# A change to a kernel

A Trainium2 kernel in raw Bass. Each change is traced through the code before it is run; then its result is given, and at the end why.

## The inputs

From the reference program:

~~~python
kernel_name = 'mk_adj_resnorm_d1_adj_r2_083a4a'
_drawn_inputs = setup_inputs
def setup_inputs(seed: int=0):
    np.random.seed(seed)
    _w = jnp.asarray
    def _rec_inputs():
        import jax
        import jax.numpy as jnp
        _gk = jax.random.key(seed)
        x = -0.001547 + 1.001 * jax.random.normal(jax.random.fold_in(_gk, 1), (1354, 64), jnp.float32)
        _w = (1.0 + jnp.arange(1354, dtype=jnp.float32)) ** (-0.5)
        _w = _w / _w.mean()
        _pij = jnp.clip(0.0014771 * _w[:, None] * _w[None, :], 0.0, 1.0)
        _a = jax.random.uniform(jax.random.fold_in(_gk, 2), (1354, 1354)) < _pij
        _a = jnp.logical_or(_a, jnp.eye(1354, dtype=bool))
        _af = _a.astype(jnp.float32)
        _af = _af * jax.random.uniform(jax.random.fold_in(_gk, 3), (1354, 1354), jnp.float32, 0.05, 1)
        adj = _af
        return (x, adj)
    x, adj = _rec_inputs()
    def _L0_gnn_setup():
        import jax, jax.numpy as jnp
        import numpy as np
        def _laplacian(A):
            d = jnp.sum(A, axis=-1)
            dinv = 1.0 / jnp.sqrt(d)
            return A * dinv[:, None] * dinv[None, :]
        def _poly(A, theta):
            t = jax.nn.sigmoid(theta)
            N = A.shape[-1]
            P = jnp.eye(N, dtype=A.dtype)
            seg = P
            for i in range(theta.shape[0]):
                seg = seg @ A
                P = P + seg * t[i]
            return P
        key = jax.random.key(seed)
        k1, k2, k3, k4 = jax.random.split(key, 4)
        N, DIN, DOUT, K_CHEB = (2048, 64, 64, 2)
        return {'x': jax.random.normal(k1, (N, DIN), dtype=jnp.float32), 'A': jax.random.uniform(k2, (N, N), dtype=jnp.float32), 'theta': jax.random.normal(k3, (K_CHEB,), dtype=jnp.float32), 'W': jax.random.normal(k4, (DOUT, DIN), dtype=jnp.float32) / np.float32(np.sqrt(DIN)), 'b': jnp.zeros((DOUT,), dtype=jnp.float32), 'k': 4}
    _L0_gnn_all = _L0_gnn_setup()
    _L0_gnn_in = {k: v for k, v in _L0_gnn_all.items() if k in ('theta', 'W', 'b')}
    del _L0_gnn_all
    return {'x': x, 'adj': adj, 'L0_gnn_theta': _L0_gnn_in['theta'], 'L0_gnn_W': _L0_gnn_in['W'], 'L0_gnn_b': _L0_gnn_in['b']}
def setup_inputs(seed=0):
    import zlib
    import numpy as np
    out = dict(_drawn_inputs(seed))
    spreads = {'L0_gnn_b': (0.0, 0.1)}
    factors = {'L0_gnn_theta': 64.0}
    for name, (base, spread) in spreads.items():
        noise = np.random.default_rng([zlib.crc32(name.encode()), seed]).standard_normal(out[name].shape)
        drawn = base * np.exp(spread * noise) if base else spread * noise
        out[name] = jnp.asarray(drawn.astype(out[name].dtype))
    for name, factor in factors.items():
        out[name] = (out[name] * factor).astype(out[name].dtype)
    return out
~~~

## The kernel

This version passes the check below. Parts that the changes do not touch are left out, as marked.

~~~python
import concourse.bass as bass
import concourse.mybir as mybir
from contextlib import ExitStack
def program(nc, x, adj, adj_tail, adj_t, pairs, first, xw_t, bias, tail_diags, out):
    f32, f32r, u32 = mybir.dt.float32, mybir.dt.float32r, mybir.dt.uint32
    ALU = mybir.AluOpType
    ACT = mybir.ActivationFunctionType
    AX = mybir.AxisListType
    N, C = x.shape
    TOP = 4
    EPS = 1e-5
    T = (N + 127) // 128
    LAST = N - 128 * (T - 1)
    KW = T - 1
    X, Y = KW, KW + 1
    K = KW + 2
    LO_FROM = {X: 64, Y: 96}
    NPAD = 128 * T
    BANK = 512
    CHUNKS = [(c, min(BANK, N - c)) for c in range(0, N, BANK)]
    SET = BANK * len(CHUNKS)
    FINAL = 3
    ENDING = 128
    CUT = FINAL * 128
    LAST_CHUNKS = [(N - BANK, BANK), (CUT, N - CUT - BANK), (ENDING, CUT - ENDING), (0, ENDING)]
    LAST_BANKS = [0, 1, 2, 7]
    RING = 4
    LOADS = K + T + T - RING
    QS = 4
    GS = 3
# ... lines 31 to 47 stand in the diff
        def sem(name):
            return ctx.enter_context(nc.semaphore(name))
# ... lines 50 to 57 stand in the diff
        h = sb("h", [128, T, C])
        keep = sb("keep", [128, PICKED + 132 + 2 * LAST])
        top = sb("top", [128, T, 8])
        top_at = sb("top_at", [128, T, 8], u32)
        coef = sb("coef", [128, T, TOP])
        t_gate = sb("t_gate", [128, 2])
        rowsum = sb("rowsum", [128, K])
        part_sum = sb("part_sum", [128, 3])
        rinv_k = sb("rinv_k", [128, K])
        t0_diag = sb("t0_diag", [128, 128])
# ... lines 68 to 79 left out
        stats = sb("stats", [128, 6])
        mean_var = sb("mean_var", [128, T, 2])
        eps = sb("eps", [128, 1])
        std = sb("std", [128, T])
        rstd = sb("rstd", [128, T])
        late_top = sb("late_top", [128, 8])
        early_up = sb("early_up", [128, TOP])
        beats = sb("beats", [128, TOP])
        winners = sb("winners", [128, 8])
        plain = sb("plain", [128, 2])
        at_raw = at_flat[:, :].rearrange("p (b k i) -> p b k i", b=2, k=K)
        pair_raw = at_flat[:, :].rearrange("p (k b i) -> p k b i", k=K, b=2)
        picked = keep[:, 0:PICKED].rearrange("p (s j c) -> p s j c", s=GS, j=TOP)
        first_pair = keep[:, PICKED - 256:PICKED].rearrange("p (b i) -> p b i", b=2)
        ident = keep[:, PICKED:PICKED + 128]
        th_sb = keep[:, PICKED + 128:PICKED + 130]
        tail_mask = keep[:, PICKED + 130:PICKED + 132]
        tail_diag = keep[:, PICKED + 132:PICKED + 132 + 2 * LAST]
        xt_sb = q[:, 0, 0:XW]
        wt_sb = q[:, 0, XW:XW + C]
        bias_sb = q[:, 1, C:2 * C]
        y_sb = q[:, 3, 0:T * C]
        ps = ctx.enter_context(nc.psum_tensor("ps", [128, 8 * BANK], f32))
# ... lines 103 to 118 stand in the diff
        a_in = [sem(f"a_in{i}") for i in range(RING)]
        half_in = [sem(f"half_in{i}") for i in range(2)]
        pair_in = [sem(f"pair_in{k}") for k in range(K)]
        third_in = [sem(f"third_in{k}") for k in range(K)]
        at_in = [sem(f"at_in{i}") for i in range(2)]
        first_in, bias_in, x_in, xw_in, const_in = (
            sem("first_in"), sem("bias_in"), sem("x_in"), sem("xw_in"), sem("const_in"))
        y_mm, y_copied, y_out = sem("y_mm"), sem("y_copied"), sem("y_out")
        warm_ready = sem("warm_ready")
        gate_ready, cleared, t0_ready, h_init = sem("gate_ready"), sem("cleared"), sem("t0_ready"), sem("h_init")
        part_ready, part_summed, first_sum, hi_full = (
            sem("part_ready"), sem("part_summed"), sem("first_sum"), sem("hi_full"))
        first_hi = sem("first_hi")
        rinv_ready, scale_ready = sem("rinv_ready"), sem("scale_ready")
        lo_full, tail_ready = sem("lo_full"), sem("tail_ready")
        diag_sum, diag_hi, y_masked, y_ready = sem("diag_sum"), sem("diag_hi"), sem("y_masked"), sem("y_ready")
        pair_hi, pair_lo, third_scaled, third_hi = (
            sem("pair_hi"), sem("pair_lo"), sem("third_scaled"), sem("third_hi"))
        diag_scaled, diag_in, at_scaled = sem("diag_scaled"), sem("diag_in"), sem("at_scaled")
        masked = sem("masked")
        hi_head, hi_tail = sem("hi_head"), sem("hi_tail")
        lo_head, lo_tail = sem("lo_head"), sem("lo_tail")
        steps_done = sem("steps_done")
        degree_ready = sem("degree_ready")
        sqrt_ready, newton, vec_ready, turned, vec_out, vec_in = (
            sem("sqrt_ready"), sem("newton"), sem("vec_ready"), sem("turned"), sem("vec_out"), sem("vec_in"))
        a_used, dots_done, summed = sem("a_used"), sem("dots_done"), sem("summed")
        tile_done, evacuated, chunk_done = sem("tile_done"), sem("evacuated"), sem("chunk_done")
        scaled, diag_added, maxed, ranked, coef_ready, parts = (
            sem("scaled"), sem("diag_added"), sem("maxed"), sem("ranked"), sem("coef_ready"), sem("parts"))
        gathered = [sem(f"gathered{i}") for i in range(GS)]
        last_picked = [sem(f"last_picked{j}") for j in range(TOP)]
        early_turned, compared, turned_t, final_in, weight_in, kept_in, final_done = (
# ... lines 152 to 164 stand in the diff
            return 16 * sum(ring_slot(j) == s for j in range(1, n + 1)) + (16 if split else 0)
        def loads_of(k):
            return k // RING + (1 if k % RING else 0)
        @block.sync
        def _(sp):
            def load_a(n):
                if n >= K + T:
                    sp.wait_ge(a_used, T + 1 + n - K - T)
                elif n >= K + RING:
                    sp.wait_ge(a_used, n - K - RING + 1)
                elif n >= RING:
                    sp.wait_ge(lo_full, n - RING + 1)
                if n >= K:
                    k = n - K if n < K + T else LOADS - 1 - n
                    src = adj[k * 128:k * 128 + rows(k), :]
                elif n >= KW:
                    src = adj_tail[(n - KW) * 128:(n - KW + 1) * 128, :]
# ... lines 182 to 184 left out
                if n == K + T - 1:
                    sp.dma_start(a_ring[0:EVEN, s, :], src[0:EVEN, :]).then_inc(a_in[s], 16)
                    sp.dma_start(a_ring[EVEN:LAST, s, :], src[EVEN:LAST, :]).then_inc(a_in[s], 16)
                else:
                    sp.dma_start(a_ring[0:src.shape[0], s, :], src).then_inc(a_in[s], 16)
            def load_pair(k):
                sp.dma_start(at_flat[:, 256 * k:256 * k + 256], pairs[k]).then_inc(pair_in[k], 16)
            def load_third(k):
                if k == Y:
                    sp.wait_ge(y_ready, 1)
                elif k:
                    if k > 1:
                        sp.wait_ge(pair_hi, k - 1)
                    if k < KW:
                        sp.wait_ge(pair_lo, k + 1)
# ... lines 200 to 206 stand in the diff
                    sp.dma_start(vec_dram[i].rearrange("(t g c) -> g t c", g=4, c=32)[g],
                                 in_rows[32 * g:32 * g + T, :]).then_inc(vec_out, 16)
                sp.wait_ge(vec_out, 64 * (i + 1))
                if i:
                    sp.wait_ge(dots_done, i)
                sp.dma_start(row_vec[:, :], vec_dram[i][0:N].partition_broadcast(128)).then_inc(vec_in, 16)
            sp.dma_start(a_ring[:, 0, 0:HALF], adj[0:128, 0:HALF]).then_inc(half_in[0], 16)
            sp.dma_start(a_ring[:, 0, HALF:N], adj[0:128, HALF:N]).then_inc(half_in[1], 16)
            sp.dma_start(q[:, 0, 0:XW + C], xw_t).then_inc(xw_in, 16)
# ... lines 216 to 218 left out
            sp.dma_start(tail_diag, tail_diags).then_inc(const_in, 16)
# ... lines 220 to 230 left out
            spread(1)
            for n in range(K + T, LOADS):
                load_a(n)
            spread(2)
            sp.wait_ge(y_out, 64)
            sp.wait_ge(dots_done, 2)
            sp.dma_start(y_keep.rearrange("p (t c) -> p t c", c=C),
                         y_dram[0:CUT, :].rearrange("(t p) c -> p t c", p=128)).then_inc(kept_in, 16)
# ... lines 239 to 250 stand in the diff
            def high(k):
                act.wait_ge(a_in[k % RING], 16 * loads_of(k))
                nc.scalar.activation(b_hi[:, k, :], a_ring[:, k % RING, :], ACT.Copy,
                                     accum_out=rowsum[:, k:k + 1]).then_inc(hi_full, 1)
            def pair_high(k):
                act.wait_ge(pair_in[k], 16)
                act.wait_ge(scale_ready, k + 1)
                nc.scalar.activation(at_hi[:, :, k, :], pair_raw[:, k, :, :], ACT.Copy,
                                     scale=b_scale[:, k:k + 1]).then_inc(pair_hi, 1)
# ... lines 260 to 262 left out
            for i, part in enumerate((slice(0, HALF), slice(HALF, EIGHTH))):
                act.wait_ge(half_in[i], 16)
                nc.scalar.activation(b_hi[:, 0, part], a_ring[:, 0, part], ACT.Copy,
                                     accum_out=part_sum[:, i:i + 1]).then_inc(part_ready, 1)
            act.wait_ge(first_in, 16)
            nc.scalar.activation(t_gate[:, :], th_sb, ACT.Sigmoid).then_inc(gate_ready, 1)
            nc.scalar.activation(b_hi[:, 0, EIGHTH:N], a_ring[:, 0, EIGHTH:N], ACT.Copy).then_inc(part_ready, 1)
            for k in range(1, K):
                high(k)
                if k > 1:
                    pair_high(k)
            def root(i):
                act.wait_ge(vec_ready, 3 * i + 1)
# ... lines 276 to 282 stand in the diff
                    if k not in diagonal_blocks(m):
                        nc.scalar.activation(at_raw[:, m % 2, k, :], at_raw[:, m % 2, k, :], ACT.Copy,
# ... lines 285 to 290 stand in the diff
                    act.wait_ge(diag_in, m)
                    nc.scalar.activation(at_hi[:, b, 0:HEAD, :], at_raw[:, b, 0:HEAD, :], ACT.Copy).then_inc(hi_head, 1)
                    nc.scalar.activation(at_hi[:, b, HEAD:K, :], at_raw[:, b, HEAD:K, :], ACT.Copy).then_inc(hi_tail, 1)
                if m == 3:
                    root(1)
                if m == 0:
                    act.wait_ge(newton, 4)
                if m == 1:
                    act.wait_ge(h_init, 1)
                if m == 3:
# ... lines 301 to 319 stand in the diff
            nc.scalar.activation(final_t, final_t_ps, ACT.Copy).then_inc(final_in, 1)
# ... lines 321 to 331 stand in the diff
                for c, cw in chunks:
                    mm = nc.tensor.matmul(ps[:, m * SET + c:m * SET + c + cw], left[:, m, k, :],
                                          right[:, k, c:c + cw], start=start, stop=stop)
                return mm
            def y_products():
                pe.wait_ge(xw_in, 16)
                for i in range(T - Y_SPLIT):
                    for side in range(2):
                        m = side * Y_SPLIT + i
                        if side or m < Y_SPLIT:
                            p = slice(side * C, side * C + C)
                            mm = nc.tensor.matmul(y_ps[side][0:rows(m), i * C:i * C + C],
                                                  xt_sb[p, i * 128:i * 128 + rows(m)], wt_sb[p, :],
                                                  start=True, stop=True)
                mm.then_inc(y_mm, 1)
            pe.wait_ge(warm_ready, 1)
            for n in range(WARM):
                nc.tensor.matmul(ps[:, 2 * SET:2 * SET + BANK], warm[:, 0:128], warm[:, 128:128 + BANK],
# ... lines 350 to 380 left out
            for m in range(2):
                for k in range(KW - 1, K):
                    if m == 0:
                        pe.wait_ge(pair_hi, k - 1)
                        pe.wait_ge(lo_full, k + 1)
                        if k < KW:
                            pe.wait_ge(pair_lo, k + 1)
                        if k == Y:
                            pe.wait_ge(y_ready, 1)
                    mm = product(m, k, at_hi, b_hi, stop=(k == K - 1))
                    if k < KW:
                        product(m, k, at_hi, b_lo)
                        mm = product(m, k, at_lo, b_hi)
                    if k == K - 1:
                        mm.then_inc(tile_done, 1)
                    elif m == 0:
                        mm.then_inc(steps_done, 1)
            def products(k):
                return [(at_hi, b_hi), (at_hi, b_lo), (at_lo, b_hi)] if k < KW else [(at_hi, b_hi)]
            def step(b, w, k, base, chunks=CHUNKS):
                for n, (left, right) in enumerate(products(k)):
                    for c, cw in chunks:
# ... lines 403 to 409 stand in the diff
                        if k == 0:
                            pe.wait_ge(lo_head, 2 * i + (b + 1))
                        if k == HEAD:
# ... lines 413 to 428 stand in the diff
                    nc.tensor.matmul(ps[:, 2 * SET:2 * SET + BANK], at_hi[:, 0, 0, :], b_hi[:, 0, 0:BANK],
                                     start=True, stop=True)
            pe.wait_ge(evacuated, T - 1)
            pe.wait_ge(scaled, T + 2)
            turn_final(final, final_t_ps, range(ENDING // 128, FINAL))
            fill(2)
            pe.wait_ge(scaled, T + 3)
            turn_final(final, final_t_ps, range(ENDING // 128))
            fill(3)
            pe.wait_ge(compared, 2)
            turn_final(rest, rest_t_ps, range(FINAL))
# ... lines 440 to 451 stand in the diff
        def _(dve):
# ... lines 453 to 459 stand in the diff
                nc.vector.reciprocal(rinv_k[:, k:k + 1], rowsum[:, k:k + 1]).then_inc(rinv_ready, 1)
                dve.wait_ge(rinv_ready, k + 1)
            def scale_of(k):
                nc.vector.tensor_tensor(b_scale[:, k:k + 1], rinv_k[:, k:k + 1], t_gate[:, 1:2],
                                        ALU.mult).then_inc(scale_ready, 1)
            def low(k):
                p = slice(LO_FROM.get(k, 0), 128)
                lo = b_lo[:, k, :] if k < KW else b_hi[p, k, :]
                nc.vector.tensor_tensor(lo, a_ring[p, k % RING, :], b_hi[p, k, :].bitcast(f32),
                                        ALU.subtract).then_inc(lo_full, 1)
            def pair_low(k, raw, halves=slice(0, 2)):
# ... lines 471 to 474 left out
                return nc.vector.scalar_tensor_tensor(at_lo[:, halves, k, :], raw[:, halves, :], b_scale[:, k:k + 1],
                                                      at_hi[:, halves, k, :].bitcast(f32), ALU.mult, ALU.subtract)
            def other_high(k, raw):
                nc.vector.tensor_scalar(at_hi[:, 1 - k, k, :], raw[:, 1 - k, :], rinv_k[:, k:k + 1], t_gate[:, 1:2],
                                        ALU.mult, ALU.mult).then_inc(first_hi, 1)
            def diagonal_half(m, raw):
# ... lines 481 to 571 left out
            nc.vector.tensor_tensor(h[:, 0:T - 1, :], h[:, 0:T - 1, :],
                                    bias_sb.unsqueeze(1).broadcast_to([128, T - 1, C]), ALU.add)
            nc.vector.tensor_tensor(h[0:LAST, T - 1, :], h[0:LAST, T - 1, :], bias_sb[0:LAST, :],
                                    ALU.add).then_inc(h_init, 1)
            dots(0)
            nc.vector.tensor_tensor(u[:, :], dot[:, :], rinv[:, :], ALU.mult).then_inc(dots_done, 1)
            dve.wait_ge(dots_done, 1)
            nc.vector.tensor_scalar(work[:, 1, :], u[:, :], t_gate[:, 1:2], None, ALU.mult).then_inc(summed, 1)
            dve.wait_ge(summed, 1)
            turn(1, nc.vector.scalar_tensor_tensor(to_rows[:, 0:T], d[:, :], t_gate[:, 0:1], work[:, 1, :],
                                                   ALU.mult, ALU.add))
            dots(1)
            nc.vector.tensor_tensor(deg2[:, :], dot[:, :], d[:, :], ALU.mult).then_inc(dots_done, 1)
            dve.wait_ge(dots_done, 2)
            nc.vector.tensor_scalar(deg2[:, :], deg2[:, :], 1.0, None, ALU.add).then_inc(summed, 1)
            dve.wait_ge(summed, 2)
            inverse_root(1, deg2[:, :], e[:, :])
# ... lines 589 to 656 stand in the diff
                dve.wait_ge(coef_ready, m + 1)
                for j in range(first, TOP):
                    if j > first:
# ... lines 660 to 686 stand in the diff
                    mix(m - 1)
# ... lines 688 to 693 stand in the diff
            scale_part(0)
            normalise(0, 0, T - 2)
            scale_part(1)
            rank_early()
            mix(T - 2)
            normalise(1, T - 2, T - 1)
            scale_part(2)
# ... lines 701 to 705 left out
        def _(pool):
            def masked_y(y_raw, y_half, ready, count):
                pool.tensor_scalar(y_raw, y_raw, tail_mask[:, 1:2], None, ALU.mult).then_inc(masked, 1)
                pool.tensor_scalar(y_half, y_half.bitcast(f32), tail_mask[:, 0:1], None, ALU.mult).then_inc(masked, 1)
                pool.wait_ge(masked, 2 * count)
                pool.tensor_tensor(y_half, y_half.bitcast(f32), y_raw, ALU.add).then_inc(*ready)
            def third_parts(k):
                raw = pair_raw[:, k, 0, :]
# ... lines 714 to 716 left out
                else:
                    pool.wait_ge(tile_done, 1)
                pool.tensor_scalar(raw, raw, b_scale[:, k:k + 1], None, ALU.mult).then_inc(third_scaled, 1)
                if k == 2:
                    pool.wait_ge(third_scaled, 3)
                    pool.tensor_tensor(raw, raw, t0_diag[:, :], ALU.add).then_inc(third_scaled, 1)
                pool.wait_ge(third_scaled, k + (1 if k < 2 else 2))
                pool.tensor_copy(at_hi[:, 0, k, :], raw).then_inc(third_hi, 1)
                if k == X:
                    return
                pool.wait_ge(third_hi, k + 1)
                if k < KW:
                    lo = pool.tensor_tensor(at_lo[:, 0, k, :], raw, at_hi[:, 0, k, :].bitcast(f32), ALU.subtract)
                    if k == HEAD - 1:
                        lo.then_inc(lo_head, 1)
                else:
                    masked_y(raw, at_hi[:, 0, Y, :], (lo_tail, 1), 1)
            def diagonal_of(m):
                raw = at_raw[:, m % 2, :, :]
                pool.wait_ge(at_in[m % 2], 16 * ((m - 1) // 2))
# ... lines 737 to 745 stand in the diff
                    pool.tensor_tensor(raw[:, X:K, 0:LAST], raw[:, X:K, 0:LAST],
                                       tail_diag.rearrange("p (s i) -> p s i", s=2), ALU.add).then_inc(diag_in, 1)
            def low_half(m):
                b = m % 2
                pool.wait_ge(hi_head, m - 2)
                pool.tensor_tensor(at_lo[:, b, 0:HEAD, :], at_raw[:, b, 0:HEAD, :],
                                   at_hi[:, b, 0:HEAD, :].bitcast(f32), ALU.subtract).then_inc(lo_head, 1)
                pool.wait_ge(hi_tail, m - 2)
                pool.tensor_tensor(at_lo[:, b, HEAD:KW, :], at_raw[:, b, HEAD:KW, :],
                                   at_hi[:, b, HEAD:KW, :].bitcast(f32), ALU.subtract)
                masked_y(at_raw[:, b, Y, :], at_hi[:, b, Y, :], (lo_tail, 1), m - 1)
            def gather(m):
# ... lines 758 to 768 stand in the diff
            for k in range(K):
                if k == 3:
                    pool.dma_start(bias_sb, bias.partition_broadcast(128)).then_inc(bias_in, 16)
                    pool.dma_start(h[:, 0:T - 1, :], x[0:(T - 1) * 128, :].rearrange("(t p) c -> p t c", p=128)
                                   ).then_inc(x_in, 16)
                    pool.dma_start(h[0:LAST, T - 1, :], x[(T - 1) * 128:N, :]).then_inc(x_in, 16)
                if k == 5:
                    pool.wait_ge(const_in, 16)
                    pool.tensor_scalar(tail_diag, tail_diag, t_gate[:, 0:1], None, ALU.mult).then_inc(tail_ready, 1)
                if k == 6:
                    pool.wait_ge(y_copied, 1)
                    pool.dma_start(y_dram[0:(T - 1) * 128, :].rearrange("(t p) c -> p t c", p=128),
                                   y_sb[:, 0:(T - 1) * C].rearrange("p (t c) -> p t c", c=C)).then_inc(y_out, 16)
                    pool.dma_start(y_dram[(T - 1) * 128:N, :], y_sb[0:LAST, (T - 1) * C:]).then_inc(y_out, 16)
                    pool.dma_start(y_right_dram[0:(T - 1 - FINAL) * 128, :].rearrange("(t p) c -> p t c", p=128),
                                   y_sb[:, FINAL * C:(T - 1) * C].rearrange("p (t c) -> p t c", c=C)).then_inc(y_out, 16)
                    pool.dma_start(y_right_dram[(T - 1 - FINAL) * 128:N - CUT, :], y_sb[0:LAST, (T - 1) * C:]).then_inc(y_out, 16)
# ... lines 786 to 800 left out
def _tail_rows(n):
    import numpy as _np
    whole = n // 128 * 128
    rest = _np.arange(whole + 64, n)
# ... lines 805 to 809 left out
    at = 64
    for at, kind in ((64, (1, 0)), (64 + len(rest), (-1, 1)), (96, (1, 0))):
# ... lines 812 to 814 left out
_SHAPE = (1354, 64)
def kernel(**inputs):
# ... lines 817 to 823 left out
    whole, tiles = n // 128, (n + 127) // 128
    tail, mask = _tail_rows(n)
    adj_t = _np.zeros((tiles, 128, whole + 2, 128), adj.dtype)
    steps = _np.concatenate([_np.arange(whole * 128), tail]).reshape(whole + 2, 128)
    for m in range(tiles):
        part = adj[m * 128:(m + 1) * 128]
# ... lines 830 to 847 left out
    for name, a in laid_out.items():
        a = _np.ascontiguousarray(a)
        arrays[f"in_{name}"] = a
        args.append(nc.dram_tensor(f"in_{name}", a.shape, _mybir.dt.from_np(a.dtype), kind="ExternalInput").ap())
    args.append(nc.dram_tensor("out_0", _SHAPE, _mybir.dt.float32, kind="ExternalOutput").ap())
# ... lines 853 to 855 left out
~~~

## The check

Each version is built for the chip and then run in the instruction-level simulator with its race detector on. The run must end, and the outputs must be finite and agree with the reference within bounds. A version can fail by a data race, a semaphore race, a deadlock, NaN or inf, wrong values, a read of memory that it has not written, or a refusal by the build. The simulator fills memory that was never written with NaN and refuses most reads of bytes that still belong to an earlier tile.

## Change 1, to the kernel above

~~~diff
--- before.py
+++ after.py
@@ -31,17 +31,21 @@
     HALF = N // 2
     EIGHTH = 7 * 128
     EVEN = 64
-    STORED = 38
     CLOSING = 768
-    PICKS = 80
+    TURN_AT = 2
     Y_SPLIT = T // 2
     XW = N - 128 * Y_SPLIT
     PICKED = 768
     FIRST = 256 + 128 + 4
     HEAD = 6
     WARM = 12
+    SHORT = T - 3
+    TILE = [*range(SHORT), T - 1, *range(SHORT, T - 1)]
+    PAIR = 2 * LAST
     def rows(t):
         return 128 if t < T - 1 else LAST
+    def raw_at(c):
+        return [0, 1, 2, 6][c // 3] * BANK + c % 3 * PAIR
     with ExitStack() as ctx:
         def sb(name, shape, dt=f32):
             return ctx.enter_context(nc.sbuf_tensor(name, shape, dt))
@@ -50,8 +54,9 @@
         b_hi = sb("b_hi", [128, K, N], f32r)
         b_lo = sb("b_lo", [128, KW, N], f32r)
         at_flat = sb("at_raw", [128, 2 * K * 128])
-        at_hi = sb("at_hi", [128, 2, K, 128], f32r)
-        at_lo = sb("at_lo", [128, 2, KW, 128], f32r)
+        at_split = sb("at_split", [128, 2 * K + 2 * KW, 128], f32r)
+        at_hi = at_split[:, 0:2 * K, :].rearrange("p (b k) i -> p b k i", b=2)
+        at_lo = at_split[:, 2 * K:, :].rearrange("p (b k) i -> p b k i", b=2)
         a_ring = sb("a_ring", [128, RING, N])
         q = sb("q", [128, QS, N])
         row_vec = sb("row_vec", [128, N])
@@ -103,16 +108,17 @@
         warm = q[:, 3, 0:(BANK + 128) // 2].bitcast(mybir.dt.bfloat16)
         y_ps = [ps[:, 2 * SET:2 * SET + Y_SPLIT * C], ps[:, 2 * SET + BANK:2 * SET + BANK + (T - Y_SPLIT) * C]]
         unread = keep[:, 0:PICKED].bitcast(mybir.dt.bfloat16)[:, 0:N]
-        final = a_ring[0:LAST, 0, CLOSING + 8:CLOSING + 8 + CUT]
-        closing = a_ring[0:LAST, 0, CLOSING:CLOSING + 8 + CUT]
-        rest = a_ring[0:LAST, 0, 0:CUT]
-        final_t = a_ring[:, 1, 0:FINAL * LAST]
+        final = a_ring[:, 0, CLOSING + 8:CLOSING + 8 + CUT]
+        closing = a_ring[:, 0, CLOSING:CLOSING + 8 + CUT]
+        rest = a_ring[:, 0, 0:CUT]
+        final_t = a_ring[:, 1, 0:FINAL * 128]
         y_keep = a_ring[:, 2, 0:FINAL * C]
-        parts_up = a_ring[0:LAST, 0, BANK:BANK + 2 * C]
-        weight_t = a_ring[:, 3, 0:FINAL * LAST]
-        final_t_ps = ps[:, SET:SET + FINAL * LAST]
-        rest_t_ps = ps[:, SET + BANK:SET + BANK + FINAL * LAST]
-        final_ps = ps[0:LAST, SET + 2 * BANK:SET + 2 * BANK + C]
+        parts_up = a_ring[:, 0, BANK:BANK + 2 * C]
+        short_raw = a_ring[:, 3, 0:T * LAST].rearrange("p (c i) -> p c i", i=LAST)
+        weight_t = a_ring[:, 3, 0:FINAL * 128]
+        final_t_ps = ps[:, SET:SET + FINAL * 128]
+        rest_t_ps = ps[:, SET + BANK:SET + BANK + FINAL * 128]
+        final_ps = ps[:, SET + 2 * BANK:SET + 2 * BANK + C]
         y_dram = nc.dram_tensor("y_dram", [N, C], f32, kind="Internal").ap()
         y_right_dram = nc.dram_tensor("y_right_dram", [N - CUT, C], f32, kind="Internal").ap()
         vec_dram = [nc.dram_tensor(f"vec{i}_dram", [NPAD], f32, kind="Internal").ap() for i in range(3)]
@@ -152,13 +158,21 @@
             sem("early_turned"), sem("compared"), sem("turned_t"), sem("final_in"), sem("weight_in"),
             sem("kept_in"), sem("final_done"))
         plain_ready, parts_scaled = sem("plain_ready"), sem("parts_scaled")
+        raw_done, raw_copied, raw_summed = sem("raw_done"), sem("raw_copied"), sem("raw_summed")
         mixed, h_stats, h_moments = sem("mixed"), sem("h_stats"), sem("h_moments")
         std_ready, rstd_ready, normed, stored = sem("std_ready"), sem("rstd_ready"), sem("normed"), sem("stored")
+        whole = ps[:, 0:SET].rearrange("p (n w) -> p n w", w=BANK)[:, :, 0:3 * PAIR].rearrange(
+            "p n (c h i) -> p n c h i", c=3, h=2)
+        short_parts = [(short_raw[:, 0:9, :].rearrange("p (n c) i -> p n c i", c=3), whole[:, :, :, 0, :],
+                        whole[:, :, :, 1, :])]
+        for c in range(9, T):
+            p, at = rows(c), raw_at(c)
+            short_parts.append((short_raw[0:p, c, :], ps[0:p, at:at + LAST], ps[0:p, at + LAST:at + PAIR]))
         block = ctx.enter_context(nc.Block())
         def ring_slot(n):
             return n % RING if n < K + T else (K + T - 1 - (n - K - T)) % RING
         def diagonal_blocks(m):
-            return [m] if m < T - 1 else [X, Y]
+            return [TILE[m]] if m != SHORT else [X, Y]
         def arrivals(n):
             s = ring_slot(n)
             split = n >= K + T - 1 and s == ring_slot(K + T - 1)
@@ -200,7 +214,7 @@
                 sp.dma_start(pair_raw[:, k, 0, :], adj_t[2, :, k, :]).then_inc(third_in[k], 16)
             def load_at(m):
                 sp.wait_ge(lo_tail, max(m - 3, 1))
-                sp.dma_start(at_raw[:, m % 2, :, :], adj_t[m]).then_inc(at_in[m % 2], 16)
+                sp.dma_start(at_raw[:, m % 2, :, :], adj_t[TILE[m]]).then_inc(at_in[m % 2], 16)
             def spread(i):
                 sp.wait_ge(turned, i + 1)
                 for g in range(4):
@@ -239,12 +253,12 @@
             for m in range(6, T):
                 load_at(m)
             sp.wait_ge(normed, T - 2)
-            sp.dma_start(out[0:(T - 2) * 128, :].rearrange("(t p) c -> p t c", p=128),
-                         h[:, 0:T - 2, :]).then_inc(stored, 16)
-            sp.wait_ge(normed, T - 1)
-            sp.dma_start(out[(T - 2) * 128:(T - 1) * 128, :], h[:, T - 2, :]).then_inc(stored, 16)
-            sp.wait_ge(normed, T)
-            sp.dma_start(out[(T - 1) * 128:(T - 1) * 128 + STORED, :], h[0:STORED, T - 1, :]).then_inc(stored, 16)
+            sp.dma_start(out[0:SHORT * 128, :].rearrange("(t p) c -> p t c", p=128), h[:, 0:SHORT, :]).then_inc(stored, 16)
+            sp.dma_start(out[(T - 1) * 128:N, :], h[0:LAST, T - 1, :]).then_inc(stored, 16)
+            for m in (T - 2, T - 1):
+                t = TILE[m]
+                sp.wait_ge(normed, m + 1)
+                sp.dma_start(out[t * 128:t * 128 + 128, :], h[:, t, :]).then_inc(stored, 16)
             sp.wait_ge(stored, 64)
         @block.scalar
         def _(act):
@@ -276,7 +290,7 @@
                 nc.scalar.activation(work[:, 0, :], rinv[:, :], ACT.Sqrt).then_inc(sqrt_ready, 1)
             root(0)
             def scaled_blocks(m):
-                return (K - 1) * (m - 2) - (1 if m == T - 1 else 0)
+                return (K - 1) * (m - 2) - (1 if m >= SHORT else 0)
             def scale_blocks(m):
                 act.wait_ge(at_in[m % 2], 16 * ((m - 1) // 2))
                 for k in range(K):
@@ -285,6 +299,10 @@
                                              scale=b_scale[:, k:k + 1]).then_inc(at_scaled, 1)
             for m in range(T - 1):
                 b = m % 2
+                if m == SHORT:
+                    act.wait_ge(raw_done, 1)
+                    for part, high, low in short_parts:
+                        nc.scalar.activation(part, low, ACT.Copy).then_inc(raw_copied, 1)
                 act.wait_ge(tile_done, m + 1)
                 if 3 <= m + 2 < T:
                     act.wait_ge(at_scaled, scaled_blocks(m + 2))
@@ -301,19 +319,19 @@
                     act.wait_ge(y_out, 64)
                 if m >= QS:
                     act.wait_ge(ranked, m - QS + 1)
-                nc.scalar.activation(q[:, m % QS, :], ps[:, b * SET:b * SET + N], ACT.Copy,
-                                     scale=d[:, m:m + 1]).then_inc(evacuated, 1)
+                p, t = rows(TILE[m]), TILE[m]
+                nc.scalar.activation(q[0:p, m % QS, :], ps[0:p, b * SET:b * SET + N], ACT.Copy,
+                                     scale=d[0:p, t:t + 1]).then_inc(evacuated, 1)
                 if m + 3 < T:
                     scale_blocks(m + 3)
             def deviation(lo, hi):
-                p = rows(hi - 1)
                 act.wait_ge(h_moments, hi)
-                nc.scalar.activation(std[0:p, lo:hi], mean_var[0:p, lo:hi, 1], ACT.Sqrt, bias=eps[0:p, :]
+                nc.scalar.activation(std[:, lo:hi], mean_var[:, lo:hi, 1], ACT.Sqrt, bias=eps[:, :]
                                      ).then_inc(std_ready, 1)
             deviation(0, T - 2)
             act.wait_ge(maxed, T)
             for j in range(TOP):
-                nc.scalar.activation(early_up[0:LAST, j:j + 1], top[0:LAST, T - 1, TOP - 1 - j:TOP - j], ACT.Copy
+                nc.scalar.activation(early_up[:, j:j + 1], top[:, T - 1, TOP - 1 - j:TOP - j], ACT.Copy
                                      ).then_inc(early_turned, 1)
             deviation(T - 2, T - 1)
             act.wait_ge(turned_t, 2)
@@ -321,11 +339,9 @@
             act.wait_ge(plain_ready, 1)
             for j in range(2):
                 act.wait_ge(last_picked[j], 16)
-                nc.scalar.activation(parts_up[:, j * C:j * C + C], picked[0:LAST, (T - 1) % GS, j, :], ACT.Copy,
-                                     scale=plain[0:LAST, j:j + 1]).then_inc(parts_scaled, 1)
+                nc.scalar.activation(parts_up[:, j * C:j * C + C], picked[:, (T - 1) % GS, j, :], ACT.Copy,
+                                     scale=plain[:, j:j + 1]).then_inc(parts_scaled, 1)
             deviation(T - 1, T)
-            act.wait_ge(normed, T)
-            act.dma_start(out[(T - 1) * 128 + STORED:N, :], h[STORED:LAST, T - 1, :]).then_inc(stored, 16)
         @block.tensor
         def _(pe):
             def product(m, k, left, right, chunks=CHUNKS, start=False, stop=False):
@@ -403,7 +419,7 @@
                         mm = nc.tensor.matmul(ps[0:w, base + c:base + c + cw], left[:, b, k, 0:w],
                                               right[:, k, c:c + cw], start=(k == 0 and n == 0), stop=(k == K - 1))
                 return mm
-            with pe.Fori(0, (T - 3) // 2) as i:
+            with pe.Fori(0, (SHORT - 2) // 2) as i:
                 for b in range(2):
                     pe.wait_ge(evacuated, 2 * i + (b + 1))
                     for k in range(K):
@@ -413,16 +429,52 @@
                             pe.wait_ge(lo_tail, 2 * i + (b + 1))
                         mm = step(b, 128, k, b * SET)
                     mm.then_inc(tile_done, 1)
+            def short_products():
+                for k in range(K):
+                    if k == 0:
+                        pe.wait_ge(lo_head, SHORT - 1)
+                    if k == HEAD:
+                        pe.wait_ge(lo_tail, SHORT - 1)
+                    for c in range(T):
+                        p, at = rows(c), raw_at(c)
+                        cc = slice(c * 128, c * 128 + p)
+                        new = k == 0 and c % 3 == 0
+                        if k < KW:
+                            both = at_split[:, k:2 * K + k + 1:2 * K, 0:LAST]
+                            nc.tensor.matmul(ps[0:p, at:at + PAIR].rearrange("p (h i) -> p h i", h=2), b_hi[:, k, cc], both,
+                                             start=new, stop=False, skip_group_check=True)
+                            nc.tensor.matmul(ps[0:p, at:at + LAST], b_lo[:, k, cc], at_hi[:, 0, k, 0:LAST],
+                                             start=False, stop=False, skip_group_check=True)
+                        else:
+                            mm = nc.tensor.matmul(ps[0:p, at:at + LAST], b_hi[:, k, cc], at_hi[:, 0, k, 0:LAST],
+                                                  start=False, stop=(k == K - 1), skip_group_check=True)
+                mm.then_inc(raw_done, 1)
+            def turn_short():
+                pe.wait_ge(raw_summed, 3)
+                for c in range(T):
+                    p = rows(c)
+                    mm = nc.tensor.transpose(ps[0:LAST, c * 128:c * 128 + p], short_raw[0:p, c, :], ident[0:p, 0:p])
+                mm.then_inc(tile_done, 1)
+            pe.wait_ge(evacuated, SHORT - 1)
+            short_products()
+            pe.wait_ge(evacuated, SHORT)
+            pe.wait_ge(lo_head, SHORT)
+            pe.wait_ge(lo_tail, SHORT)
+            for k in range(K):
+                mm = step(1, 128, k, SET)
+                if k == TURN_AT:
+                    turn_short()
+            mm.then_inc(tile_done, 1)
             pe.wait_ge(evacuated, T - 2)
             pe.wait_ge(lo_tail, T - 2)
             for n, (c, cw) in enumerate(LAST_CHUNKS):
                 for k in range(K):
-                    mm = step(0, LAST, k, LAST_BANKS[n] * BANK - c, [(c, cw)])
+                    mm = step(0, 128, k, LAST_BANKS[n] * BANK - c, [(c, cw)])
                 mm.then_inc(chunk_done, 1)
             def turn_final(source, result, blocks):
                 for t in blocks:
-                    mm = nc.tensor.transpose(result[:, t * LAST:t * LAST + LAST], source[:, t * 128:t * 128 + 128],
-                                             ident[0:LAST, 0:LAST])
+                    mm = nc.tensor.transpose(result[:, t * 128:t * 128 + 128], source[:, t * 128:t * 128 + 128],
+                                             ident)
                 mm.then_inc(turned_t, 1)
             def fill(count):
                 for n in range(count):
@@ -440,12 +492,12 @@
             fill(2)
             for j in range(2):
                 pe.wait_ge(parts_scaled, j + 1)
-                nc.tensor.matmul(final_ps, ident[0:LAST, 0:LAST], parts_up[:, j * C:j * C + C],
+                nc.tensor.matmul(final_ps, ident, parts_up[:, j * C:j * C + C],
                                  start=(j == 0), stop=False)
             pe.wait_ge(weight_in, 1)
             pe.wait_ge(kept_in, 16)
             for t in range(FINAL):
-                mm = nc.tensor.matmul(final_ps, weight_t[:, t * LAST:t * LAST + LAST], y_keep[:, t * C:t * C + C],
+                mm = nc.tensor.matmul(final_ps, weight_t[:, t * 128:t * 128 + 128], y_keep[:, t * C:t * C + C],
                                       start=False, stop=(t == FINAL - 1))
             mm.then_inc(final_done, 1)
         @block.vector
@@ -453,7 +505,8 @@
             nc.vector.memset(warm, 0.0).then_inc(warm_ready, 1)
             nc.vector.memset(eps[:, :], EPS)
             nc.vector.memset(dot[:, :], 1.0)
-            nc.vector.memset(top_at[:, T - 1, :], 0)
+            nc.vector.memset(top_at[:, SHORT, :], 0)
+            nc.vector.memset(mean_var[:, SHORT, :], 1.0)
             nc.vector.memset(winners[:, :], 0.0)
             nc.vector.memset(to_rows[:, :], 0.0).then_inc(cleared, 1)
             def inverse_of(k):
@@ -589,68 +642,69 @@
             turn(2, nc.vector.tensor_tensor(to_rows[:, 0:T], d[:, :], e[:, :], ALU.mult))
             dve.wait_ge(vec_in, 48)
             def add_diagonal(m, after):
-                p = rows(m)
-                mm = slice(m * 128, m * 128 + p)
+                t, p = TILE[m], rows(TILE[m])
+                mm = slice(t * 128, t * 128 + p)
                 dve.wait_ge(scaled, after)
-                nc.vector.scalar_tensor_tensor(q[0:p, m % QS, mm], ident[0:p, 0:p], e[0:p, m:m + 1],
+                nc.vector.scalar_tensor_tensor(q[0:p, m % QS, mm], ident[0:p, 0:p], e[0:p, t:t + 1],
                                                q[0:p, m % QS, mm], ALU.mult, ALU.add).then_inc(diag_added, 1)
                 dve.wait_ge(diag_added, m + 1)
             def locate(m):
-                p = rows(m)
+                t, p = TILE[m], rows(TILE[m])
                 dve.wait_ge(maxed, m + 1)
                 nc.vector.max_index(top_at[0:p, m, :], top[0:p, m, :], q[0:p, m % QS, :]).then_inc(ranked, 1)
-                nc.vector.tensor_scalar(coef[0:p, m, :], top[0:p, m, 0:TOP], e[0:p, m:m + 1], None,
+                nc.vector.tensor_scalar(coef[0:p, m, :], top[0:p, m, 0:TOP], e[0:p, t:t + 1], None,
                                         ALU.mult).then_inc(coef_ready, 1)
             def rank(m):
-                s = q[:, m % QS, :]
+                p = rows(TILE[m])
+                s = q[0:p, m % QS, :]
                 dve.wait_ge(evacuated, m + 1)
-                nc.vector.tensor_tensor(s, s, row_vec[:, :], ALU.mult).then_inc(scaled, 1)
+                nc.vector.tensor_tensor(s, s, row_vec[0:p, :], ALU.mult).then_inc(scaled, 1)
                 add_diagonal(m, m + 1)
-                nc.vector.max(top[:, m, :], s).then_inc(maxed, 1)
+                nc.vector.max(top[0:p, m, :], s).then_inc(maxed, 1)
                 locate(m)
             def scale_part(n):
-                m, p = T - 1, LAST
+                m, t = T - 1, TILE[T - 1]
                 c, cw = LAST_CHUNKS[n]
-                s = q[0:p, m % QS, c:c + cw] if c >= CUT else final[:, c:c + cw]
+                s = q[:, m % QS, c:c + cw] if c >= CUT else final[:, c:c + cw]
                 bank = LAST_BANKS[n] * BANK
                 dve.wait_ge(chunk_done, n + 1)
-                nc.vector.scalar_tensor_tensor(s, ps[0:p, bank:bank + cw], d[0:p, m:m + 1],
-                                               row_vec[0:p, c:c + cw], ALU.mult, ALU.mult).then_inc(scaled, 1)
+                nc.vector.scalar_tensor_tensor(s, ps[:, bank:bank + cw], d[:, t:t + 1],
+                                               row_vec[:, c:c + cw], ALU.mult, ALU.mult).then_inc(scaled, 1)
                 if n == 0:
                     add_diagonal(m, T + n)
                 else:
                     dve.wait_ge(scaled, T + n)
                 if n == 1:
                     dve.wait_ge(parts, 1)
-                    nc.vector.max(top[0:p, m, :], q[0:p, m % QS, c - 8:c + cw]).then_inc(maxed, 1)
+                    nc.vector.max(top[:, m, :], q[:, m % QS, c - 8:c + cw]).then_inc(maxed, 1)
                 elif n == 3:
                     dve.wait_ge(parts, 2)
-                    nc.vector.max(late_top[0:p, :], closing[:, 0:8 + ENDING]).then_inc(parts, 1)
+                    nc.vector.max(late_top[:, :], closing[:, 0:8 + ENDING]).then_inc(parts, 1)
                 else:
-                    nc.vector.max(q[0:p, m % QS, CUT - 8:CUT] if n == 0 else closing[:, 0:8], s).then_inc(parts, 1)
+                    nc.vector.max(q[:, m % QS, CUT - 8:CUT] if n == 0 else closing[:, 0:8], s).then_inc(parts, 1)
             def rank_early():
-                m, p = T - 1, LAST
+                m, t = T - 1, TILE[T - 1]
                 dve.wait_ge(maxed, T)
-                nc.vector.max_index(top_at[0:p, m, :], top[0:p, m, :], q[0:p, m % QS, CUT:N]).then_inc(ranked, 1)
+                nc.vector.max_index(top_at[:, m, :], top[:, m, :], q[:, m % QS, CUT:N]).then_inc(ranked, 1)
             def weigh_final():
-                m, p = T - 1, LAST
-                late = late_top[0:p, 0:TOP]
+                m, t = T - 1, TILE[T - 1]
+                late = late_top[:, 0:TOP]
                 dve.wait_ge(parts, 3)
                 dve.wait_ge(early_turned, TOP)
-                nc.vector.tensor_tensor(winners[0:p, 0:TOP], late, early_up[0:p, :], ALU.max).then_inc(compared, 1)
+                nc.vector.tensor_tensor(winners[:, 0:TOP], late, early_up[:, :], ALU.max).then_inc(compared, 1)
                 dve.wait_ge(compared, 1)
-                nc.vector.match_replace(rest, winners[0:p, :], final, 0.0).then_inc(compared, 1)
-                nc.vector.tensor_tensor(beats[0:p, :], late, early_up[0:p, :], ALU.is_lt).then_inc(compared, 1)
+                nc.vector.match_replace(rest, winners[:, :], final, 0.0).then_inc(compared, 1)
+                nc.vector.tensor_tensor(beats[:, :], late, early_up[:, :], ALU.is_lt).then_inc(compared, 1)
                 dve.wait_ge(compared, 3)
-                nc.vector.tensor_tensor(plain[0:p, :], beats[0:p, 0:2], early_up[0:p, 0:2], ALU.mult
+                nc.vector.tensor_tensor(plain[:, :], beats[:, 0:2], early_up[:, 0:2], ALU.mult
                                         ).then_inc(plain_ready, 1)
-                nc.vector.scalar_tensor_tensor(coef[0:p, m, 2:TOP], beats[0:p, 2:TOP], e[0:p, m:m + 1],
-                                               early_up[0:p, 2:TOP], ALU.mult, ALU.mult).then_inc(coef_ready, 1)
+                nc.vector.scalar_tensor_tensor(coef[:, m, 2:TOP], beats[:, 2:TOP], e[:, t:t + 1],
+                                               early_up[:, 2:TOP], ALU.mult, ALU.mult).then_inc(coef_ready, 1)
                 dve.wait_ge(final_in, 1)
                 dve.wait_ge(turned_t, 3)
                 nc.vector.tensor_tensor(weight_t, final_t, rest_t_ps, ALU.subtract).then_inc(weight_in, 1)
             def mix(m):
-                p = rows(m)
+                t, p = TILE[m], rows(TILE[m])
                 first = 0 if m < T - 1 else 2
                 if m < T - 1:
                     dve.wait_ge(gathered[m % GS], 16 * TOP * (m // GS + 1))
@@ -660,27 +714,31 @@
                         dve.wait_ge(mixed, TOP * m + j - first)
                     if m == T - 1:
                         dve.wait_ge(last_picked[j], 16)
-                    nc.vector.scalar_tensor_tensor(h[0:p, m, :], picked[0:p, m % GS, j, :], coef[0:p, m, j:j + 1],
-                                                   h[0:p, m, :], ALU.mult, ALU.add).then_inc(mixed, 1)
+                    nc.vector.scalar_tensor_tensor(h[0:p, t, :], picked[0:p, m % GS, j, :], coef[0:p, m, j:j + 1],
+                                                   h[0:p, t, :], ALU.mult, ALU.add).then_inc(mixed, 1)
                 dve.wait_ge(mixed, TOP * (m + 1) - first)
                 if m == T - 1:
                     dve.wait_ge(final_done, 1)
-                    nc.vector.scalar_tensor_tensor(h[0:p, m, :], final_ps, e[0:p, m:m + 1], h[0:p, m, :],
+                    nc.vector.scalar_tensor_tensor(h[0:p, t, :], final_ps, e[0:p, t:t + 1], h[0:p, t, :],
                                                    ALU.mult, ALU.add).then_inc(mixed, 1)
                     dve.wait_ge(mixed, TOP * T + 1 - first)
                 if m:
                     dve.wait_ge(h_moments, m)
-                nc.vector.bn_stats(stats[0:p, :], h[0:p, m, :]).then_inc(h_stats, 1)
+                nc.vector.bn_stats(stats[0:p, :], h[0:p, t, :]).then_inc(h_stats, 1)
                 dve.wait_ge(h_stats, m + 1)
                 nc.vector.bn_aggr(mean_var[0:p, m, :], stats[0:p, :]).then_inc(h_moments, 1)
             def normalise(i, lo, hi):
-                p = rows(hi - 1)
                 dve.wait_ge(std_ready, i + 1)
-                nc.vector.reciprocal(rstd[0:p, lo:hi], std[0:p, lo:hi]).then_inc(rstd_ready, 1)
+                nc.vector.reciprocal(rstd[:, lo:hi], std[:, lo:hi]).then_inc(rstd_ready, 1)
                 dve.wait_ge(rstd_ready, i + 1)
                 for m in range(lo, hi):
-                    nc.vector.tensor_scalar(h[0:p, m, :], h[0:p, m, :], mean_var[0:p, m, 0:1], rstd[0:p, m:m + 1],
+                    t, p = TILE[m], rows(TILE[m])
+                    nc.vector.tensor_scalar(h[0:p, t, :], h[0:p, t, :], mean_var[0:p, m, 0:1], rstd[0:p, m:m + 1],
                                             ALU.subtract, ALU.mult).then_inc(normed, 1)
+            def add_short():
+                for n, (part, high, low) in enumerate(short_parts):
+                    dve.wait_ge(raw_copied, n + 1)
+                    nc.vector.tensor_tensor(part, high, part, ALU.add).then_inc(raw_summed, 1)
             for m in range(T - 4):
                 rank(m)
                 if m:
@@ -688,6 +746,7 @@
             rank(T - 4)
             mix(T - 5)
             mix(T - 4)
+            add_short()
             rank(T - 3)
             mix(T - 3)
             rank(T - 2)
@@ -737,9 +796,10 @@
                 for k in diagonal_blocks(m):
                     pool.tensor_scalar(raw[:, k, :], raw[:, k, :], b_scale[:, k:k + 1], None, ALU.mult
                                        ).then_inc(diag_scaled, 1)
-                if m < T - 1:
-                    pool.wait_ge(diag_scaled, m - 2)
-                    pool.tensor_tensor(raw[:, m, :], raw[:, m, :], t0_diag[:, :], ALU.add).then_inc(diag_in, 1)
+                if m != SHORT:
+                    t = TILE[m]
+                    pool.wait_ge(diag_scaled, m - 2 if m < SHORT else m - 1)
+                    pool.tensor_tensor(raw[:, t, :], raw[:, t, :], t0_diag[:, :], ALU.add).then_inc(diag_in, 1)
                 else:
                     pool.wait_ge(diag_scaled, m - 1)
                     pool.wait_ge(tail_ready, 1)
@@ -758,11 +818,10 @@
                 pool.wait_ge(ranked, m + 1)
                 if m >= GS:
                     pool.wait_ge(mixed, TOP * (m - GS + 1))
-                p = 128 if m < T - 1 else PICKS
                 for j in range(TOP):
                     a = j if m < T - 1 else TOP - 1 - j
-                    pool.indirect_dma_start(picked[0:p, m % GS, j, :], None, y_dram if m < T - 1 else y_right_dram,
-                                            bass.IndirectOffsetOnAxis(top_at[0:p, m, a:a + 1], 0)
+                    pool.indirect_dma_start(picked[:, m % GS, j, :], None, y_dram if m < T - 1 else y_right_dram,
+                                            bass.IndirectOffsetOnAxis(top_at[:, m, a:a + 1], 0)
                                             ).then_inc(gathered[m % GS] if m < T - 1 else last_picked[j], 16)
             pool.wait_ge(gate_ready, 1)
             pool.tensor_scalar(t0_diag[:, :], ident, t_gate[:, 0:1], None, ALU.mult).then_inc(t0_ready, 1)
~~~

### Trace

1. Hunks in order.
   - Constants: `SHORT = 8` (T=11, LAST=74, K=12, KW=10), `TILE=[0..7,10,8,9]`, `PAIR=148`, `raw_at`.
   - `at_hi` and `at_lo` become views of one `at_split` of 24+20 blocks, the same bytes as before.
   - `final`, `closing`, `rest`, `parts_up`, `weight_t` and the PSUM views grow to 128 partitions or columns. New `short_raw` lies in `a_ring` slot 3, 814 words.
   - Semaphores `raw_done`, `raw_copied`, `raw_summed`; list `short_parts`; `diagonal_blocks`; `load_at`; output stores.
   - ScalarE: copies at `m == SHORT`, `scaled_blocks`, evacuation rows. TensorE: Fori of 3 trips, `short_products`, `turn_short`, a 128-row last tile.
   - VectorE: two memsets, `TILE` indices, `add_short`. Pool: diagonal counts, full gathers.

2. Does the new stationary/moving layout address the right blocks? `at_split[:, k:2 * K + k + 1:2 * K, 0:LAST]` takes indices k and 24+k. `at_hi` with b=0 is index k; `at_lo` with b=0 is 24+k. For k=9 the stop is 34, inside 44. `b_hi[:, k, cc]` is the stationary side, so the result is the transposed tile: columns of the matrix on partitions, 74 rows along free. Output `[p, 2, 74]` is 148 contiguous words. Legal, and the right operands.

3. PSUM layout. c=0..8 lie in banks 0, 1, 2 at words 0, 148, 296, the highest end 444. c=9 and 10 lie in bank 6 at 0 and 148. No output crosses a bank.

4. Written bits. `new = k == 0 and c % 3 == 0` fires at c=0, 3, 6, 9, each with p=128, so each clears its bank on all four quadrants. c=1 at k=0 finds clear bits and overwrites columns 148..295; its `b_lo` product then adds. c=10 has 74 partitions under c=9's clear. Nobody restarts a bank later. For k=10, 11 only the high half is added, matching `products(k)`. This is the Trainium skill's PSUM idiom of one `first_mm` per bank with disjoint columns. Groups interleave soundly.

5. TensorE waits. The old Fori tile m waited m-1 on `evacuated`, `lo_head` and `lo_tail`. Now i=0..2 covers tiles 2..7. Tile 8 waits 7 (`SHORT - 1`), tile 9 waits 8. `evacuated` 7 means tile 6 has left set 0; 8 means tile 7 has left set 1. The last tile waits 9 on both. `tile_done` reaches 8 after tile 7, 9 at `turn_short`, 10 at tile 9. ScalarE at m=8 waits 9, so it evacuates only transposed data. Consistent.

6. Is bank 6 free for c=9, 10? Its earlier users are the warm-up and `y_ps`. ScalarE waits `y_out` 64 at m=3 before its evacuation, and `y_out` follows `y_copied`; `evacuated` 7 therefore covers that read. Later `fill` writes bank 6 after TensorE has waited `raw_summed` 3. Ordered on both sides.

7. Short path by hand. `raw_done` rides on the last matmul, and the skill says matmuls complete in program order. ScalarE copies low halves: entry 0 (banks 0-2), 1 (bank 6, c=9), 2 (bank 6, c=10). VectorE adds high to part, each after `raw_copied` n+1. `add_short` has one PSUM input and one SBUF input, three free dims (3, 3, 74). `raw_summed` 3 is all three entries, so the transposes into banks 0-2 follow every read. Transposes give [74, p] at c*128, four per bank, the last ending at 1354. Tile 9's open group stays in banks 3-5.

8. Could two engines meet in bank 6? VectorE's add for c=9 waits only `raw_copied` 2, while ScalarE's copy of c=10 reads the same bank with no wait between. The skill warns that a ScalarE read against a VectorE read of one bank and quadrant also collides on silicon. In time, VectorE first runs entry 0, 666 elements from PSUM, by the skill's formula about 0.8 µs, starting only after copy 0; the two remaining copies are 74 elements each. Overlap is improbable, both accesses are reads, and no bytes conflict. This remains a small unordered pair rather than a certain fault.

9. Is `a_ring` slot 3 free? VectorE's `dots` precede every `rank`, and ScalarE has waited `ranked` from m=4 onward. Ring loads precede `dots`. `weight_t` overwrites the slot after `turned_t` 3, later than the transposes on the in-order TensorE. Closed.

10. New wait cycle? TensorE inside tile 9 waits VectorE's `add_short`, which follows `mix(7)`, which needs `gather(7)`. ScalarE at m=8 writes tile 10's `at_hi` only after `turn_short`. If Pool placed `low_half(10)` before `gather(7)`, Pool would wait on itself through that chain. The Pool loop, lines 786-800, is left out, so its order cannot be read. `gather(7)` itself needs `ranked` 8 and `mixed` 20, both met without tile 8. Tile 9's `low_half` needs ScalarE's m=7 work, before the new waits. No cycle appears in the printed lines.

11. Counts of the operand preparation. `scaled_blocks`: tile 8 has 10 ScalarE blocks, the others 11; the total through m≥8 is 11(m-2)-1. `diag_scaled`: tile 8 gives 2, so tiles 9 and 10 wait m-1, which is 8 and 9. `diag_in` stays one per tile. `raw[:, t, :]` with t=8, 9 are ordinary blocks. The overwrite of `at_hi` b=0 by tile 10 waits `tile_done` 9, after `short_products`.

12. Rows never written? Tile 8 fills 74 partitions only. `top_at[:, SHORT]` is cleared, so the full gather reads row 0 for the rest. `mean_var[:, SHORT, :]` is set to 1.0, so `deviation(0, 9)` and the reciprocal over 128 rows read written values. `coef` and `q` are read at 0:p. The last tile writes `top`, `top_at`, `late_top`, `early_up` and `winners` on all 128.

13. Last tile t=9: its diagonal is columns 1152..1279, inside chunk 0 (842..1353), so `add_diagonal` in n=0 is still right. `final_t_ps` is 384 words in bank 3, `rest_t_ps` in bank 4, `final_ps` in bank 5, after `evacuated` 10. `y_keep` weights pair with 128-wide blocks.

14. Stores: after `normed` 9 tiles 0..7 and 10 are ready; 10 gives t=8, 11 gives t=9. All 1354 rows are covered by four DMAs, 64 on `stored`. ScalarE's old store and its wait went together.

15. Weighing. Every count and range in the printed lines agrees. The riskiest new access is the transposition into banks 0-2, closed by `pe.wait_ge(raw_summed, 3)`. What remains is the unseen Pool order (a hang) and the bank 6 read pair (a conflict). A pass is forecast.

Verdict before the run: it passes the check (chance of passing: 76 in 100).

### Result

The version failed with a data race.

~~~text
PsumBankConflict: PSUM bank conflict (core 0): DVE READ(ps) and the earlier Activation READ(ps) both use PSUM bank 6, partitions 0-31, and nothing orders them: the earlier instruction is Activation instruction #141 and engine DVE is only synchronized with Activation instructions through #140.
Prior Instruction I-421 : ACT Activation out=[dt.float32@a_ring_set+4802:[[5416, 74], [1, 74]]] in=[dt.float32@ps_set+3294:[[4096, 74], [1, 74]], 0, 1, 0] func=ActivationFunctionType.Copy  update:S[raw_copied]++1
Current Instruction I-1864 : DVE TensorTensor wait:S[raw_copied]>=2 out=[dt.float32@a_ring_set+4728:[[5416, 128], [1, 74]]] in=[dt.float32@ps_set+3072:[[4096, 128], [1, 74]], dt.float32@a_ring_set+4728:[[5416, 128], [1, 74]]] op=AluOpType.add  update:S[raw_summed]++1
~~~

## Trying a fix

Step 8 found this: VectorE's I-1864, the c=9 add, waits `raw_copied` 2, while ScalarE's I-421, the c=10 copy, reads PSUM bank 6 unordered. Disjoint bytes excuse nothing. Both bank 6 adds need all three copies; only entry 0 may start after one.

~~~diff
--- before.py
+++ after.py
@@ -738,5 +738,5 @@
             def add_short():
                 for n, (part, high, low) in enumerate(short_parts):
-                    dve.wait_ge(raw_copied, n + 1)
+                    dve.wait_ge(raw_copied, len(short_parts) if n else 1)
                     nc.vector.tensor_tensor(part, high, part, ALU.add).then_inc(raw_summed, 1)
             for m in range(T - 4):
~~~

Both adds in bank 6 now follow every ScalarE copy there, while entry 0 keeps its earlier start in banks 0 to 2. The three copies wait only on `raw_done`, so no wait cycle arises, and `raw_summed` still ends at 3. VectorE reached this add after `mix(7)`, so `gather(7)` was not blocked. A later fault in the last tile, gathers or stores could still be hidden. Chance of passing: 81 in 100.

The patched version passed the check.

The run confirms that the added order removes the bank 6 conflict, and that no deadlock or wrong value lay behind it; the patched version was not run on a chip. The patch cures the fault. It gives up one overlap, c=9's add beside c=10's copy, and keeps the whole design of the change.

## Why change 1 failed

The rule is the Trainium skill's, in its page on PSUM: two different engines may not access one bank and 32-partition quadrant at once, reads against reads and disjoint columns included. Before the change ScalarE alone evacuated tiles 0 to 9, and VectorE alone took the last tile's chunks.

A chip does not arbitrate: by that page an overlap raises `PSUM_COLLISION` and spoils reads. Timing makes it improbable here but excludes nothing.

The trace in hindsight. Step 8 found the exact pair and then let it go on "Overlap is improbable, both accesses are reads, and no bytes conflict". None of these excuses it. Time is not an order, and the rule that the step itself had cited covers reads and disjoint columns. What decides is whether a semaphore orders the two accesses, and step 8 had itself answered that with "no wait between"; step 7 had already stated the wait, `raw_copied` n+1, and placed entries 1 and 2 in bank 6.

Step 15's "Every count and range in the printed lines agrees" is false for that wait. The step then ranked a known unordered access as a leftover risk and forecast a pass.

The hang raised in step 10 did not occur: the patched version's run ended, and the repair changes only the wait count.

To carry over. When one engine drains PSUM piece by piece while another follows on a per-piece count, check the wait by bank and quadrant, reads included: pieces sharing a bank and quadrant need the count of the last of them. An unordered pair there is a fault even if the timing makes overlap improbable.
